# A change to a kernel

A Trainium2 kernel in raw Bass. Each change is traced through the code before it is run; then its result is given, and at the end why.

## The inputs

From the reference program:

~~~python
kernel_name = 'mk_prb_d4_jaxref_r8_eeb7b3'
~~~

The reference program's inputs, by name, type and shape:

~~~text
L0_attn_x: float32 [2, 1024, 128]
L0_attn_W_in: float32 [128, 384]
L0_attn_b_in: float32 [384]
L0_attn_k0: float32 [1, 128, 128]
L0_attn_k1: float32 [1, 128, 128]
L0_attn_gamma: float32 [128]
L0_attn_beta: float32 [128]
L0_attn_W_out: float32 [128, 128]
L0_attn_b_out: float32 [128]
L0_ffn_router_w: float32 [64, 128]
L0_ffn_e_bias: float32 [64]
L0_ffn_Wg: float32 [64, 128, 64]
L0_ffn_Wu: float32 [64, 128, 64]
L0_ffn_Wd: float32 [64, 64, 128]
L0_ffn_SWg: float32 [128, 128]
L0_ffn_SWu: float32 [128, 128]
L0_ffn_SWd: float32 [128, 128]
L1_attn_Wq: float32 [128, 1024]
L1_attn_Wk: float32 [128, 1024]
L1_attn_Wv: float32 [128, 1024]
L1_attn_Wo: float32 [1024, 128]
L1_ffn_w_gate: float32 [352, 128]
L1_ffn_w_up: float32 [352, 128]
L1_ffn_w_down: float32 [128, 352]
L2_attn_wq_sem: float32 [128, 64]
L2_attn_wk_sem: float32 [128, 64]
L2_attn_wq_geo: float32 [128, 64]
L2_attn_wk_geo: float32 [128, 64]
L2_attn_wv: float32 [128, 128]
L2_attn_wo: float32 [128, 128]
L2_attn_k_sem_null: float32 [64]
L2_attn_k_geo_null: float32 [64]
L2_attn_v_null: float32 [128]
L2_ffn_router_w: float32 [128, 8]
L2_ffn_router_b: float32 [8]
L2_ffn_routed_w1: float32 [8, 128, 64]
L2_ffn_routed_w3: float32 [8, 128, 64]
L2_ffn_routed_w2: float32 [8, 64, 128]
L2_ffn_shared_w1: float32 [2, 128, 64]
L2_ffn_shared_w3: float32 [2, 128, 64]
L2_ffn_shared_w2: float32 [2, 64, 128]
L3_attn_W_Q: float32 [128, 128]
L3_attn_W_K: float32 [128, 128]
L3_attn_W_V: float32 [128, 128]
L3_attn_W_o: float32 [128, 128]
L3_ffn_sg_w: float32 [256, 128]
L3_ffn_su_w: float32 [256, 128]
L3_ffn_sd_w: float32 [128, 256]
L3_ffn_router_w: float32 [8, 128]
L3_ffn_routing_bias: float32 [8]
L3_ffn_wg: float32 [8, 256, 128]
L3_ffn_wu: float32 [8, 256, 128]
L3_ffn_wd: float32 [8, 128, 256]
~~~

## The kernel

This version passes the check below. Parts that the changes do not touch are left out, as marked.

~~~python
from contextlib import ExitStack
import concourse.bass as bass
import numpy as np
from concourse import mybir
F32 = mybir.dt.float32
BF16 = mybir.dt.bfloat16
ALU = mybir.AluOpType
ACT = mybir.ActivationFunctionType
AX = mybir.AxisListType
P = 128
BATCH, SEQ = 2, 1024
TOK = BATCH * SEQ
TILES = TOK // P
GRP = 512
GROUPS = TOK // GRP
HEADS = 16
EPS = 1e-5
MASKED = -1e30
CBLK = 32
CWIN = 128
CPAD = CWIN - CBLK
TAPS = 128
NBLK = SEQ // CBLK
def dram_view(ap, offset, dims):
    return bass.AP(tensor=ap.tensor, offset=offset, ap=dims)
class Chip:
    def __init__(self, nc, ctx, dram):
        self.nc, self.ctx, self.dram = nc, ctx, dram
        self.taken = []
        def resident(name, shape):
            return ctx.enter_context(nc.sbuf_tensor(name, shape, F32))
        self.x = resident("x_tokens", [P, TILES, P])
        self.xn = resident("xn_tokens", [P, TILES, P])
        self.xnT = resident("xn_channels", [P, TOK])
        self.y = resident("y_channels", [P, TOK])
        self.ident = resident("identity", [P, P])
    def scope(self):
        return Scope(self)
    def semaphore(self, name):
        self.taken.append(self.nc.alloc_semaphore(name))
        return self.taken[-1]
    def clear_semaphores(self):
        self.nc.clear_and_free_semaphores(self.taken)
        self.nc.all_engine_barrier()
        self.taken = []
class Scope:
    def __init__(self, chip):
        self.chip, self.nc = chip, chip.nc
    def __enter__(self):
        self.ctx = ExitStack()
        self.ctx.__enter__()
        return self
    def __exit__(self, *exc):
        return self.ctx.__exit__(*exc)
    def sb(self, name, shape, dt=F32):
        return self.ctx.enter_context(self.nc.sbuf_tensor(f"{name}_sb", shape, dt))
    def ps(self, name, shape, dt=F32):
        return self.ctx.enter_context(self.nc.psum_tensor(name, shape, dt))
    def sem(self, name):
        return self.chip.semaphore(name)
    def block(self):
        return self.ctx.enter_context(self.nc.Block())
def over_last(ap, n):
    return ap.unsqueeze(len(ap.shape)).to_broadcast(list(ap.shape) + [n])
def stage_load(c):
    nc = c.nc
    with c.scope() as s:
        loaded = s.sem("ld_loaded")
        block = s.block()
        @block.sync
        def _(sp):
            sp.dma_start(c.x[:, :, :], c.dram["x"].rearrange("(t p) d -> p t d", p=P)).then_inc(loaded, 16)
            sp.dma_start(c.ident[:, :], c.dram["ident"]).then_inc(loaded, 16)
            sp.wait_ge(loaded, 32)
def norm_steps(nc, dve, step_done, src, dst, scratch, stat):
    count = [0]
    def link(ins):
        count[0] += 1
        ins.then_inc(step_done, 1)
        dve.wait_ge(step_done, count[0])
    def before_root():
        link(nc.vector.tensor_reduce(out=stat[:, 0, :], in_=src, op=ALU.add, axis=AX.X))
        link(nc.vector.tensor_scalar(stat[:, 1, :], stat[:, 0, :], 1.0 / P, None, ALU.mult))
        link(nc.vector.tensor_tensor(dst, src, over_last(stat[:, 1, :], P), ALU.subtract))
        link(nc.vector.tensor_tensor(scratch, dst, dst, ALU.mult))
        link(nc.vector.tensor_reduce(out=stat[:, 2, :], in_=scratch, op=ALU.add, axis=AX.X))
        return nc.vector.tensor_scalar(stat[:, 3, :], stat[:, 2, :], 1.0 / P, EPS, ALU.mult, ALU.add)
    def after_root():
        link(nc.vector.reciprocal(stat[:, 5, :], stat[:, 4, :]))
        return nc.vector.tensor_tensor(dst, dst, over_last(stat[:, 5, :], P), ALU.mult)
# ... lines 91 to 101 left out
        def _(dve):
            before_root, after_root = norm_steps(nc, dve, step_done, c.x[:, :, :], c.xn[:, :, :], scratch[:, :, :], stat)
            before_root().then_inc(var_ready, 1)
            dve.wait_ge(root_ready, 1)
            after_root().then_inc(xn_ready, 1)
            for g in range(1, GROUPS, 2):
                dve.wait_ge(turned, g + 1)
                nc.vector.tensor_copy(c.xnT[:, g * GRP:(g + 1) * GRP], tp[g][:, :])
        @block.scalar
        def _(act):
            act.wait_ge(var_ready, 1)
            nc.scalar.activation(stat[:, 4, :], stat[:, 3, :], ACT.Sqrt).then_inc(root_ready, 1)
            for g in range(0, GROUPS, 2):
                act.wait_ge(turned, g + 1)
                nc.scalar.activation(c.xnT[:, g * GRP:(g + 1) * GRP], tp[g][:, :], ACT.Copy)
        @block.tensor
        def _(pe):
            pe.wait_ge(xn_ready, 1)
            for t in range(TILES):
                g, k = divmod(t, GRP // P)
                ins = nc.tensor.transpose(tp[g][:, k * P:(k + 1) * P], c.xn[:, t, :], c.ident[:, :])
                if k == GRP // P - 1:
                    ins.then_inc(turned, 1)
# ... lines 125 to 131 left out
        def _(pe):
            for t in range(TILES):
                g, k = divmod(t, GRP // P)
                ins = nc.tensor.transpose(tp[g][:, k, :], c.y[:, t * P:(t + 1) * P], c.ident[:, :])
                if k == GRP // P - 1:
                    ins.then_inc(turned, 1)
        @block.vector
        def _(dve):
            if also_xn:
                nc.vector.tensor_tensor(c.x[:, :, :], c.x[:, :, :], c.xn[:, :, :], ALU.add).then_inc(res_added, 1)
                dve.wait_ge(res_added, 1)
            per = GRP // P
            for g in range(GROUPS):
                dve.wait_ge(turned, g + 1)
                nc.vector.tensor_tensor(c.x[:, g * per:(g + 1) * per, :], tp[g][:, :, :],
                                        c.x[:, g * per:(g + 1) * per, :], ALU.add)
def stage_store(c):
    nc = c.nc
    with c.scope() as s:
        stored = s.sem("st_stored")
        block = s.block()
        @block.sync
        def _(sp):
            sp.dma_start(c.dram["out"].rearrange("(t p) d -> p t d", p=P), c.x[:, :, :]).then_inc(stored, 16)
            sp.wait_ge(stored, 16)
def stage_conv_branch(c):
    nc = c.nc
    with c.scope() as s:
# ... lines 160 to 184 left out
        GATES = slice(CPAD, P)
        CH = 8
        BLKS = BATCH * NBLK
        Q3 = slice(96, 128)
        @block.sync
        def _(sp):
            for i, taps in enumerate(("k0T", "k1T")):
                k = c.dram[taps]
                sp.dma_start(toep[i][:, :, :], dram_view(k, (2 * CBLK - 1) * P, [[P, P], [-P, CBLK], [1, P]])).then_inc(taps_in[i], 16)
                if i == 1:
                    sp.wait_ge(conv_done[0], P // 8)
                sp.dma_start(tail[:, :, :], dram_view(k, (CBLK - 1) * P, [[P, CBLK], [-P, CBLK], [1, P]])).then_inc(taps_in[i], 16)
# ... lines 197 to 308 left out
def rank_below(nc, link, score, lower, work, rank):
    earlier, equal = work
    shape = [P, TILES, 8, 8]
    of_j = score.unsqueeze(2).to_broadcast(shape)
    of_i = score.unsqueeze(3).to_broadcast(shape)
    link(nc.vector.tensor_tensor(equal, of_j, of_i, ALU.is_equal))
    link(nc.vector.tensor_tensor(equal, equal, lower.unsqueeze(1).to_broadcast(shape), ALU.mult))
    link(nc.vector.tensor_tensor(earlier, of_j, of_i, ALU.is_gt))
    link(nc.vector.tensor_tensor(earlier, earlier, equal, ALU.add))
    link(nc.vector.tensor_reduce(out=rank, in_=earlier, op=ALU.add, axis=AX.X))
def store_rows(sp, c, rows, shares, experts, copies, shared_rows, wait_rows, stored):
    n = 0
    for k in range(copies):
        sp.dma_start(rows.rearrange("(e k) n -> e k n", k=copies)[0:experts, k, :], shares).then_inc(stored, 16)
        n += 16
    sp.dma_start(rows[experts * copies:experts * copies + shared_rows, :], c.dram["ones"][0:shared_rows, :]).then_inc(stored, 16)
    n += 16
    sp.wait_ge(stored, n)
def stage_route_top2(c, tag, softmax, copies, rows):
    nc = c.nc
    E = 8
# ... lines 330 to 347 left out
        def _(sp):
            sp.dma_start(w[:, :], c.dram[f"{tag}_w"]).then_inc(loaded, 16)
            sp.dma_start(bias[:, :], c.dram[f"{tag}_b"].to_broadcast([P, E])).then_inc(loaded, 16)
            sp.dma_start(lower[:, :, :], c.dram["lower"].to_broadcast([P, E, E])).then_inc(loaded, 16)
            sp.wait_ge(rows_ready, GROUPS)
            store_rows(sp, c, rows, shares[:, :], E, copies, 2 * copies if copies == 1 else copies, None, stored)
# ... lines 354 to 368 left out
            def link(ins):
                count[0] += 1
                ins.then_inc(step_done, 1)
                dve.wait_ge(step_done, count[0])
# ... lines 373 to 393 left out
        def _(act):
            act.wait_ge(act_in, 1)
            if softmax:
                nc.scalar.activation(share[:, :, :], share[:, :, :], ACT.Exp).then_inc(act_out, 1)
            else:
                nc.scalar.activation(score[:, :, :], logit[:, :, :], ACT.Sigmoid).then_inc(act_out, 1)
def stage_route_grouped(c, rows):
    nc = c.nc
    E, G = 64, 8
    M = E // G
# ... lines 404 to 424 left out
        def _(sp):
            sp.dma_start(w[:, :], c.dram["r0_w"]).then_inc(loaded, 16)
            sp.dma_start(bias[:, :], c.dram["r0_b"].to_broadcast([P, E])).then_inc(loaded, 16)
            sp.dma_start(lower[:, :, :], c.dram["lower"].to_broadcast([P, G, G])).then_inc(loaded, 16)
            sp.wait_ge(rows_ready, GROUPS)
            store_rows(sp, c, rows, shares[:, :], E, 1, 2, None, stored)
# ... lines 431 to 445 left out
        def _(act):
            for i in range(2):
                act.wait_ge(logits_ready, i + 1)
                half = slice(i * TILES // 2, (i + 1) * TILES // 2)
                nc.scalar.activation(score[:, half, :], pl[i][:, :, :], ACT.Sigmoid).then_inc(scores_ready, 1)
# ... lines 451 to 453 left out
            def link(ins):
                count[0] += 1
                ins.then_inc(step_done, 1)
                dve.wait_ge(step_done, count[0])
# ... lines 458 to 495 left out
def stage_experts(c, tag, weights, rows, chunks):
    nc = c.nc
    HB = 2
    with c.scope() as s:
# ... lines 500 to 514 left out
        SET = HB * GROUPS
        half = P // 2
        def unit(k, par, g):
            return (k * HB + par) * GROUPS + g
# ... lines 519 to 546 left out
            def gate_up(k, par, g):
                n = unit(k, par, g)
                if g == 0:
                    pe.wait_ge(gu_in[par], 16 * (k + 1))
                pe.wait_ge(prod_done, n + 1)
                cols = c.xnT[:, g * GRP:(g + 1) * GRP]
                nc.tensor.matmul(gate[g % 2][:, :], w_gu[par][:, 0:P], cols, start=True, stop=True)
                nc.tensor.matmul(up[g % 2][:, :], w_gu[par][:, P:2 * P], cols, start=True, stop=True).then_inc(gu_done, 1)
            def project(k, par, g, last=False):
                n = unit(k, par, g)
                if g == 0:
                    pe.wait_ge(dn_in[par], 16 * (k + 1))
                pe.wait_ge(hidden_done, n + 3)
                nc.tensor.matmul(down[g][:, :], w_dn[par][:, :], hidden[par][:, g * GRP:(g + 1) * GRP],
                                 start=False, stop=last, skip_group_check=True).then_inc(down_done, 1)
# ... lines 562 to 578 left out
        def over_units(eng, step):
            with eng.Fori(0, chunks // HB) as k:
                for par in range(HB):
                    for g in range(GROUPS):
                        step(k, par, g)
            if chunks % HB:
                for g in range(GROUPS):
                    step(chunks // HB, 0, g)
        @block.scalar
        def _(act):
            def step(k, par, g):
                act.wait_ge(gu_done, unit(k, par, g) + 1)
                nc.scalar.activation(silu[g % 2][:, :], gate[g % 2][:, :], ACT.Silu).then_inc(silu_done, 1)
            over_units(act, step)
            act.wait_ge(down_done, SET + chunks * GROUPS)
            for g in range(0, GROUPS, 2):
                nc.scalar.activation(hidden[0][:, g * GRP:(g + 1) * GRP], down[g][:, :], ACT.Copy).then_inc(silu_done, 1)
# ... lines 596 to 599 left out
            def step(k, par, g):
                n = unit(k, par, g)
                dve.wait_ge(silu_done, n + 1)
                dve.wait_ge(hidden_done, n + 1)
                nc.vector.tensor_tensor(prod[g % 2][:, :], up[g % 2][:, :], silu[g % 2][:, :], ALU.mult).then_inc(prod_done, 1)
# ... lines 605 to 616 left out
            def step(k, par, g):
                n = unit(k, par, g)
                if g == 0:
                    pool.wait_ge(share_in[par], 32 * (k + 1))
                pool.wait_ge(prod_done, n + 3)
                pool.wait_ge(down_done, n + 1)
                cols = slice(g * GRP, (g + 1) * GRP)
                nc.gpsimd.tensor_tensor(hidden[par][:, cols], prod[g % 2][:, :], share[par][:, cols], ALU.mult).then_inc(hidden_done, 1)
            over_units(pool, step)
F32R = mybir.dt.float32r
HI, MID, LO = range(3)
Q_PARTS = (HI, HI, HI, MID, MID, LO)
K_PARTS = (HI, MID, LO, HI, MID, HI)
class Heads:
    def __init__(self, nc, tag, width, null):
        self.tag, self.width, self.null = tag, width, null
        self.small = width == 8
        self.together = 4 if self.small else 1
        self.out_rows = 32 if self.small else width + 1
        self.keys = SEQ + null
        self.part = BF16 if self.small else F32R
        self.rows = 6 * width if self.small else 3 * width
        self.moved = BF16 if self.small else F32
        if self.small:
            self.q = nc.dram_tensor(f"{tag}_q_parts", (HEADS, self.rows, BATCH, SEQ), self.moved, kind="Internal").ap()
            self.k = nc.dram_tensor(f"{tag}_k_parts", (HEADS, self.rows, BATCH, self.keys), self.moved, kind="Internal").ap()
        self.v = nc.dram_tensor(f"{tag}_v_rows", (P, HEADS, TILES, self.out_rows), F32, kind="Internal").ap()
        self.o = nc.dram_tensor(f"{tag}_sums", (HEADS * self.out_rows, TOK), F32, kind="Internal").ap()
        self.inv = nc.dram_tensor(f"{tag}_inverse", (HEADS, TOK), F32, kind="Internal").ap()
# ... lines 646 to 669 left out
        @block.sync
        def _(sp):
            for n in names:
                sp.dma_start(w[n][:, :], c.dram[f"{tag}_{n}"]).then_inc(loaded, 16)
            if rope:
                sp.dma_start(cos[:, :], c.dram["cos"]).then_inc(loaded, 16)
                sp.dma_start(sin[:, :], c.dram["sin"]).then_inc(loaded, 16)
                for b in range(BATCH):
                    with nc.allow_non_contiguous_dma(reason="the null key is a column"):
                        sp.dma_start(full["k"][:, b, SEQ:SEQ + 1], c.dram[f"{tag}_k_null"]).then_inc(loaded, 16)
            n = 0
            for i, (name, parts, rows) in enumerate((("q", Q_PARTS, h.q), ("k", K_PARTS, h.k))):
                for sem, p in ((hi_done, HI), (mid_done, MID), (lo_done, LO)):
                    sp.wait_ge(sem, i + 1)
                    for k in range(6):
                        if parts[k] == p:
                            for b in range(BATCH):
                                dst = rows[:, k * h.width:(k + 1) * h.width, b, :]
                                sp.dma_start(dst, part[name][p][:, b, :]).then_inc(stored, 16)
                                n += 16
            sp.wait_ge(v_copied, TILES)
            sp.wait_ge(v_filled, 2)
            sp.dma_start(h.v, v[:, :, :, :]).then_inc(stored, 16)
            sp.wait_ge(stored, n + 16)
        @block.gpsimd
        def _(pool):
            nc.gpsimd.memset(v[:, :, :, h.width + 1:], 0.0).then_inc(v_filled, 1)
            nc.gpsimd.memset(v[:, :, :, h.width:h.width + 1], 1.0).then_inc(v_filled, 1)
        @block.tensor
        def _(pe):
            pe.wait_ge(loaded, 16 * (len(names) + (4 if rope else 0)))
            for i, (name, g) in enumerate(order):
                if i >= 2:
                    pe.wait_ge(copied, i - 1)
                cols = c.xnT[:, g * GRP:(g + 1) * GRP]
                if rope:
                    nc.tensor.matmul(pt[i % 2][:, :], w[f"w{name}_turn"][:, :], cols, start=True, stop=True)
                nc.tensor.matmul(pq[i % 2][:, :], w[f"w{name}"][:, :], cols, start=True, stop=True).then_inc(projected, 1)
            for t in range(TILES):
                if t >= 4:
                    pe.wait_ge(v_copied, t - 3)
                nc.tensor.matmul(pv[t % 4][:, :], c.xnT[:, t * P:(t + 1) * P], w["wv"][:, :], start=True, stop=True).then_inc(v_done, 1)
        @block.vector
        def _(dve):
            count = [0]
            def link(ins):
                count[0] += 1
                ins.then_inc(step_done, 1)
                dve.wait_ge(step_done, count[0])
            if rope:
                dve.wait_ge(loaded, 16 * (len(names) + 4))
            for i, (name, g) in enumerate(order):
                dve.wait_ge(projected, i + 1)
                b, at = g // per, (g % per) * GRP
                dst = full[name][:, b, at:at + GRP]
                if rope:
                    if i:
                        dve.wait_ge(copied, i)
                    link(nc.vector.tensor_tensor(turned[:, :], pt[i % 2][:, :], sin[:, at:at + GRP], ALU.mult))
                    link(nc.vector.tensor_tensor(dst, pq[i % 2][:, :], cos[:, at:at + GRP], ALU.mult))
                    nc.vector.tensor_tensor(dst, dst, turned[:, :], ALU.add).then_inc(copied, 1)
                else:
                    nc.vector.tensor_copy(dst, pq[i % 2][:, :]).then_inc(copied, 1)
            for i, name in enumerate("qk"):
                dve.wait_ge(hi_done, i + 1)
                nc.vector.tensor_tensor(rest[name][:, :, :], full[name][:, :, :], part[name][HI][:, :, :], ALU.subtract).then_inc(rest_done, 1)
            for i, name in enumerate("qk"):
                dve.wait_ge(mid_done, i + 1)
                nc.vector.tensor_tensor(part[name][LO][:, :, :], rest[name][:, :, :], part[name][MID][:, :, :], ALU.subtract).then_inc(lo_done, 1)
        @block.scalar
        def _(act):
            for i, name in enumerate("qk"):
                act.wait_ge(copied, (i + 1) * GROUPS)
                nc.scalar.activation(part[name][HI][:, :, :], full[name][:, :, :], ACT.Copy).then_inc(hi_done, 1)
            for i, name in enumerate("qk"):
                act.wait_ge(rest_done, i + 1)
                nc.scalar.activation(part[name][MID][:, :, :], rest[name][:, :, :], ACT.Copy).then_inc(mid_done, 1)
            for t in range(TILES):
                act.wait_ge(v_done, t + 1)
                nc.scalar.activation(v[:, :, t, 0:h.width], pv[t % 4][:, :].rearrange("p (a d) -> p a d", d=h.width),
                                     ACT.Copy).then_inc(v_copied, 1)
def stage_project_v(c, h, w_v):
    nc, tag, W = c.nc, h.tag, h.width
    with c.scope() as s:
        wv = [s.sb(f"{tag}_wv{i}", [P, GRP]) for i in range(2)]
        v = s.sb(f"{tag}_v", [P, HEADS, TILES, h.out_rows])
        bank = [s.ps(f"{tag}_bank{i}", [P, GRP]) for i in range(4)]
        wv_in = s.sem(f"{tag}_wv_in")
        v_done, v_copied, v_filled, v_stored = (s.sem(f"{tag}_{n}") for n in ("v_done", "v_copied", "v_filled", "v_stored"))
        block = s.block()
        @block.sync
        def _(sp):
            for i in range(2):
                sp.dma_start(wv[i][:, :], w_v[:, i * GRP:(i + 1) * GRP]).then_inc(wv_in, 16)
            sp.wait_ge(v_filled, 1)
            for b in range(BATCH):
                half = slice(b * TILES // BATCH, (b + 1) * TILES // BATCH)
                sp.wait_ge(v_copied, 2 * half.stop)
                sp.dma_start(h.v[:, :, half, :], v[:, :, half, :]).then_inc(v_stored, 16)
            sp.wait_ge(v_stored, 16 * BATCH)
        @block.tensor
        def _(pe):
            pe.wait_ge(wv_in, 32)
            for n in range(2 * TILES):
                t, i = divmod(n, 2)
                if n >= 4:
                    pe.wait_ge(v_copied, n - 3)
                nc.tensor.matmul(bank[n % 4][:, :], c.xnT[:, t * P:(t + 1) * P], wv[i][:, :], start=True, stop=True).then_inc(v_done, 1)
        @block.scalar
        def _(act):
            half = HEADS // 2
            for n in range(2 * TILES):
                t, i = divmod(n, 2)
                act.wait_ge(v_done, n + 1)
                nc.scalar.activation(v[:, i * half:(i + 1) * half, t, 0:W],
                                     bank[n % 4][:, :].rearrange("p (a d) -> p a d", d=W), ACT.Copy).then_inc(v_copied, 1)
        @block.gpsimd
        def _(pool):
            nc.gpsimd.memset(v[:, :, :, W:W + 1], 1.0).then_inc(v_filled, 1)
def stage_attend(c, h, scale, w_qk=None):
    nc, tag, G, W = c.nc, h.tag, h.together, h.width
    units = HEADS // G * BATCH
    KT = SEQ // P
    HT = GRP // P
    NULL = KT
    steps = []
    for half in range(2):
        steps += [(half, NULL)] * h.null + [(half, t) for t in range((half + 1) * HT)]
    NS = len(steps)
    H0 = sum(1 for half, _ in steps if half == 0)
    slots = [(st, g) for st, (_, t) in enumerate(steps) for g in range(1 if t == NULL else G)]
    NSLOT = len(slots)
    slot_end = [max(n for n, (s_, _) in enumerate(slots) if s_ == st) + 1 for st in range(NS)]
    trials = [] if h.small else [("project", x, part) for part in range(2) for x in "qk"]
    NPR = len(trials)
    for half in range(2):
        trials += [("max", g, t, part) for g in range(G) for t in range(half * HT, (half + 1) * HT) for part in range(half + 1)]
        trials += [("null", half)] * h.null + [("turn", half)]
    NT_ALL = len(trials)
    turn_at = [trials.index(("turn", half)) for half in range(2)]
    RING = 3
    LAG = 1 if G > 1 else 2
    E_RING = LAG + 2
    if h.small:
        terms, max_row, max_term, lead = [97], 96, 0, 96
    else:
        terms, max_row, max_term, lead = [P, 96], W, 1, P
    NT = len(terms)
    PADK = 32 * h.null
    with c.scope() as s:
        w = None if h.small else s.sb(f"{tag}_w", [P, 4 * W])
        q = [s.sb(f"{tag}_q{i}", [P, NT, 2, G, GRP], h.part) for i in range(2)]
        k = [s.sb(f"{tag}_k{i}", [P, NT, G, SEQ + PADK], h.part) for i in range(2)]
        v = [s.sb(f"{tag}_vv{i}", [P, G, KT, h.out_rows]) for i in range(2)]
        v_null = [s.sb(f"{tag}_vn{i}", [P, G, h.out_rows]) for i in range(2)] if h.null else None
        e = [s.sb(f"{tag}_e{i}", [P, G, GRP]) for i in range(E_RING)]
        neg_max = [s.sb(f"{tag}_neg_max{i}", [P, G * HT]) for i in range(2)]
        neg_max2 = s.sb(f"{tag}_neg_max2", [P, G * HT])
        max_rows = [s.sb(f"{tag}_max_rows{i}", [G * HT, P], h.part) for i in range(2)]
        out_sb = s.sb(f"{tag}_out", [P, 2, GRP])
        mark = s.sb(f"{tag}_mark", [1, 8])
        above = s.sb(f"{tag}_above", [P, P])
        below = s.sb(f"{tag}_below", [P, P])
        above_b, below_b, ident_b = (s.sb(f"{tag}_{n}", [P, P], BF16) for n in ("above_b", "below_b", "ident_b"))
        ps = [s.ps(f"{tag}_ps{i}", [P, GRP]) for i in range(RING)]
        pm = [s.ps(f"{tag}_pm{i}", [P, GRP]) for i in range(RING)]
        po = [s.ps(f"{tag}_po{i}", [P, GRP]) for i in range(2)]
        OUT = slice(0, P if h.small else W + 1)
        consts_in, filled, masks_ready = s.sem(f"{tag}_consts"), s.sem(f"{tag}_filled"), s.sem(f"{tag}_masks")
        zero = s.sb(f"{tag}_zero", [P, 1])
        FILLS = 7 + 5 * h.null
        qk_in = [[s.sem(f"{tag}_qk_in{b}{g}") for g in range(G)] for b in range(2)]
        v_in = [s.sem(f"{tag}_v_in{b}") for b in range(2)]
        w_in, hi_done, k_doubled = (s.sem(f"{tag}_{n}") for n in ("w_in", "hi_done", "k_doubled"))
        scored, exp_done, weighed = s.sem(f"{tag}_scored"), s.sem(f"{tag}_exp"), s.sem(f"{tag}_weighed")
        trial, trial_read = s.sem(f"{tag}_trial"), s.sem(f"{tag}_trial_read")
        max_ready, max_in = s.sem(f"{tag}_max_ready"), [s.sem(f"{tag}_max_in{i}") for i in range(2)]
        out_copied = [s.sem(f"{tag}_out_copied{i}") for i in range(2)]
        out_stored = [s.sem(f"{tag}_out_stored{i}") for i in range(2)]
        block = s.block()
        last = units // 2 - 1
        def freed(u, n, total, ring):
            before = n - ring if n >= ring else max(m for m in range(total) if m % ring == n) - total
            return u * total + before + 1 + ring
        def trials_by(n):
            start, end = (0.18, 1.1) if h.small else (0.1, 1.1)
            return max(0, min(NT_ALL, int((n + 1 - start * NSLOT) / ((end - start) * NSLOT) * NT_ALL + 0.999)))
        assert trials_by(NSLOT - G) > turn_at[0] and trials_by(NSLOT + slot_end[H0 - 1] - 1) == NT_ALL
        @block.sync
        def _(sp):
            sp.dma_start(above[:, :], c.dram["mask_above"]).then_inc(consts_in, 16)
            sp.dma_start(below[:, :], c.dram["mask_below"]).then_inc(consts_in, 16)
            sp.wait_ge(filled, FILLS)
            def load_qk(i, b):
                for g in range(G):
                    head = bass.ds(i * G + g, 1)
                    sp.dma_start(q[b][0:h.rows, 0, :, g, :], h.q[head, :, b, :].rearrange("g r (x n) -> (g r) x n", x=2)).then_inc(qk_in[b][g], 16)
                    sp.dma_start(k[b][0:h.rows, 0, g, 0:h.keys], h.k[head, :, b, :].rearrange("g r n -> (g r) n")).then_inc(qk_in[b][g], 16)
            def load_w(i):
                sp.dma_start(w[:, :], w_qk[bass.ds(i, 1), :, :].rearrange("a d n -> (a d) n")).then_inc(w_in, 16)
            def load_v(i, b):
                src = h.v[:, bass.ds(i * G, G), b * KT:(b + 1) * KT, :]
                sp.dma_start(v[b][:, :, :, :], src).then_inc(v_in[b], 16)
                if h.null:
                    for g in range(G):
                        sp.dma_start(v_null[b][32 * g:32 * g + 1, g, :],
                                     c.dram[f"{tag}_v_null"][:, bass.ds(i * G + g, 1), :].rearrange("o g r -> o (g r)")).then_inc(v_in[b], 16)
            def put_max(i, b, half):
                sp.wait_ge(trial_read, RING + NT_ALL * (2 * i + b) + turn_at[half] + 1)
                dst = q[b][max_row:max_row + 1, max_term, half, :, :].rearrange("o g n -> o (g n)")
                sp.dma_start(dst.bitcast(h.moved), max_rows[half][:, :].bitcast(h.moved)).then_inc(max_in[half], 16)
            def store(i, b, half):
                sp.wait_ge(out_copied[half], 2 * i + b + 2)
                at = b * SEQ + half * GRP
                sp.dma_start(h.o[bass.ds((i * G) * h.out_rows, OUT.stop), at:at + GRP], out_sb[OUT, half, :]).then_inc(out_stored[half], 16)
            def unit(i, b, is_last):
                u = 2 * i + b
                put_max(i, b, 1)
                if not h.small and b == 0 and not is_last:
                    sp.wait_ge(trial, NT_ALL * (u + 1) + NPR)
                    load_w(i + 1)
                store(i, b, 0)
                if not (is_last and b == 1):
                    put_max(*((i + 1, 0) if b else (i, 1)), 0)
                if not is_last:
                    if h.small:
                        sp.wait_ge(scored, NSLOT * (u + 1))
                        load_qk(i + 1, b)
                    sp.wait_ge(weighed, E_RING + NS * (u + 1))
                    load_v(i + 1, b)
                store(i, b, 1)
            if not h.small:
                load_w(0)
            for b in range(2):
                if h.small:
                    load_qk(0, b)
                load_v(0, b)
            put_max(0, 0, 0)
            with sp.Fori(0, last) as i:
                for b in range(2):
                    unit(i, b, False)
            for b in range(2):
                unit(last, b, True)
            for half in range(2):
                sp.wait_ge(out_stored[half], 16 * (units + 1))
        QK_LOADS, V_LOADS = 32, 16 * (1 + G * h.null)
        @block.gpsimd
        def _(pool):
            fills = [(zero[:, :], 0.0)]
            for b in range(2):
                if h.small:
                    fills += [(q[b][:, 0, :, :, :], 0.0), (k[b][0:96, 0, :, :], 0.0), (k[b][96:97, 0, :, 0:h.keys], 1.0)]
                else:
                    fills += [(q[b][W:96, 1, :, :, :], 0.0), (k[b][W:96, 1, :, :], 0.0), (k[b][W:W + 1, 1, :, :], 1.0)]
                if h.null:
                    fills += [(k[b][96:97, 0, :, h.keys:], 0.0), (v_null[b][:, :, :], 0.0)]
            if h.null:
                fills += [(mark[:, 7:8], 0.0)]
            for n, (rows, value) in enumerate(fills):
                nc.gpsimd.memset(rows if h.small or rows.dtype == F32 else rows.bitcast(F32), value).then_inc(filled, 1)
                pool.wait_ge(filled, n + 1)
            def double_k(i, b):
                pool.wait_ge(hi_done, (2 * i + b + 1) * NPR)
                hi = k[b][0:W, 0, 0, :].bitcast(F32)
                nc.gpsimd.tensor_tensor(k[b][0:W, 1, 0, :], hi, zero[0:W, :].to_broadcast([W, SEQ]), ALU.add).then_inc(k_doubled, 1)
            if not h.small:
                with pool.Fori(0, units // 2) as i:
                    for b in range(2):
                        double_k(i, b)
        @block.tensor
        def _(pe):
            def try_max(i, b, n):
                u = 2 * i + b
                bank = pm[n % RING]
                kind, *of = trials[n]
                if h.small and kind == "max" and of[1:] == [0, 0]:
                    pe.wait_ge(qk_in[b][of[0]], QK_LOADS * (i + 1))
                if n == 0 and NPR and b == 0:
                    pe.wait_ge(w_in, 16 * (i + 1))
                if n == NPR > 0:
                    pe.wait_ge(trial_read, RING + u * NT_ALL + NPR)
                pe.wait_ge(trial_read, freed(u, n, NT_ALL, RING))
                if kind == "project":
                    x, part = of
                    at = 0 if x == "q" else 2 * W
                    first = b * SEQ + part * GRP
                    ins = nc.tensor.matmul(bank[:, :], w[:, at:at + 2 * W], c.xnT[:, first:first + GRP], start=True, stop=True)
                elif kind == "max":
                    g, t, part = of
                    lhs = q[b][0:lead, 0, t // HT, g, t % HT * P:(t % HT + 1) * P]
                    lo, hi = part * GRP, min((part + 1) * GRP, (t + 1) * P)
                    diag = hi == (t + 1) * P
                    ins = nc.tensor.matmul(bank[:, 0:hi - lo], lhs, k[b][0:lead, 0, g, lo:hi], start=True, stop=not diag)
                    if diag:
                        ins = nc.tensor.matmul(bank[:, t * P - lo:hi - lo], ident_b[:, :], above_b[:, :], start=False, stop=True)
                elif kind == "null":
                    for at in range(G * HT):
                        g, t = divmod(at, HT)
                        ins = nc.tensor.matmul(bank[:, at:at + 1], q[b][0:lead, 0, of[0], g, t * P:(t + 1) * P],
                                               k[b][0:lead, 0, g, SEQ:SEQ + 1], start=True, stop=True)
                else:
                    half, = of
                    if half:
                        pe.wait_ge(max_ready, u + 1)
                    else:
                        pe.wait_ge(trial_read, RING + u * NT_ALL + n)
                    ins = nc.tensor.transpose(bank[0:G * HT, 0:P], neg_max[half][:, :], c.ident[:, :])
                ins.then_inc(trial, 1)
            def score(i, b, n):
                u = 2 * i + b
                st, g = slots[n]
                half, t = steps[st]
                bank = ps[n % RING]
                if g == 0 and st in (0, H0):
                    pe.wait_ge(max_in[st == H0], 16 * (u + 1))
                if n == 0:
                    if not h.small:
                        pe.wait_ge(k_doubled, u + 1)
                pe.wait_ge(exp_done, freed(u, n, NSLOT, RING))
                first = half * GRP
                if t == NULL:
                    for a in range(G):
                        ins = nc.tensor.matmul(bank[32 * a:32 * a + 32, :], k[b][0:terms[0], 0, a, SEQ:SEQ + PADK],
                                               q[b][0:terms[0], 0, half, a, :], start=True, stop=True)
                else:
                    lo = max(first, t * P)
                    diag = lo == t * P
                    for m in range(NT):
                        ins = nc.tensor.matmul(bank[:, lo - first:], k[b][0:terms[m], m, g, t * P:(t + 1) * P],
                                               q[b][0:terms[m], m, half, g, lo - first:], start=m == 0, stop=m == NT - 1 and not diag)
                    if diag:
                        ins = nc.tensor.matmul(bank[:, lo - first:lo - first + P], ident_b[:, :], below_b[:, :], start=False, stop=True)
                ins.then_inc(scored, 1)
            def weigh(i, b, st):
                u = 2 * i + b
                half, t = steps[st]
                if st == 0:
                    pe.wait_ge(v_in[b], V_LOADS * (i + 1))
                if st in (0, H0):
                    pe.wait_ge(out_copied[half], u + 1)
                if st + LAG >= NS or slot_end[st + LAG] - RING < slot_end[st]:
                    pe.wait_ge(exp_done, RING + u * NSLOT + slot_end[st])
                lo = 0 if t == NULL else max(0, t * P - half * GRP)
                for g in range(G):
                    lhs = v_null[b][:, g, :] if t == NULL else v[b][:, g, t, :]
                    ins = nc.tensor.matmul(po[half][g * h.out_rows:(g + 1) * h.out_rows, lo:], lhs,
                                           e[st % E_RING][:, 0 if t == NULL else g, lo:], start=st in (0, H0),
                                           stop=st in (H0 - 1, NS - 1), skip_group_check=True)
                ins.then_inc(weighed, 1)
            def unit(i, b, before, after):
                done, own = 0, trials_by(NSLOT - 1) if before else NT_ALL
                for n, (st, g) in enumerate(slots):
                    score(i, b, n)
                    while own < trials_by(NSLOT + n):
                        try_max(i, b, own)
                        own += 1
                    while after and done < trials_by(n):
                        try_max(*after, done)
                        done += 1
                    if n + 1 == slot_end[st]:
                        if st >= LAG:
                            weigh(i, b, st - LAG)
                        elif before:
                            weigh(*before, NS - LAG + st)
                assert own == NT_ALL
            pe.wait_ge(filled, FILLS)
            pe.wait_ge(masks_ready, 3)
            for n in range(NT_ALL):
                try_max(0, 0, n)
            unit(0, 0, None, (0, 1))
            with pe.Fori(0, last) as i:
                unit(i, 1, (i, 0), (i + 1, 0))
                unit(i + 1, 0, (i, 1), (i + 1, 1))
            unit(last, 1, (last, 0), None)
            for st in range(NS - LAG, NS):
                weigh(last, 1, st)
        @block.scalar
        def _(act):
            for n, (sem, free) in enumerate(((exp_done, RING), (weighed, E_RING), (trial_read, RING), (out_copied[0], 1),
                                             (out_stored[0], 16), (out_stored[1], 16))):
                nc.scalar.activation(mark[:, n:n + 1], c.ident[0:1, 0:1], ACT.Copy).then_inc(sem, free)
            def split(i, b, n):
                _, x, part = trials[n]
                act.wait_ge(trial, (2 * i + b) * NT_ALL + n + 1)
                dst = q[b][:, 0, part, 0, :] if x == "q" else k[b][:, 0, 0, part * GRP:(part + 1) * GRP]
                nc.scalar.activation(dst, pm[n % RING][:, :], ACT.Copy).then_inc(hi_done, 1)
            def unit(i, b, after):
                u = 2 * i + b
                done = 0
                for n, (st, g) in enumerate(slots):
                    half, t = steps[st]
                    if n == 0 or slots[n - 1][0] != st:
                        act.wait_ge(weighed, freed(u, st, NS, E_RING))
                    act.wait_ge(scored, u * NSLOT + n + 1)
                    lo = 0 if t == NULL else max(0, t * P - half * GRP)
                    nc.scalar.activation(e[st % E_RING][:, g, lo:], ps[n % RING][:, lo:], ACT.Exp, scale=scale).then_inc(exp_done, 1)
                    while after and done < min(NPR, trials_by(n)):
                        split(*after, done)
                        done += 1
                    if n + 1 == slot_end[H0 + LAG]:
                        act.wait_ge(weighed, E_RING + u * NS + H0)
                        act.wait_ge(out_stored[0], 16 * (u + 1))
                        nc.scalar.activation(out_sb[OUT, 0, :], po[0][OUT, :], ACT.Copy).then_inc(out_copied[0], 1)
            for n in range(NPR):
                split(0, 0, n)
            with act.Fori(0, last) as i:
                unit(i, 0, (i, 1))
                unit(i, 1, (i + 1, 0))
            unit(last, 0, (last, 1))
            unit(last, 1, None)
        @block.vector
        def _(dve):
            dve.wait_ge(consts_in, 32)
            nc.vector.tensor_copy(above_b[:, :], above[:, :]).then_inc(masks_ready, 1)
            nc.vector.tensor_copy(below_b[:, :], below[:, :]).then_inc(masks_ready, 1)
            nc.vector.tensor_copy(ident_b[:, :], c.ident[:, :]).then_inc(masks_ready, 1)
            nc.vector.memset(mark[:, 6:7], 0.0).then_inc(out_copied[1], 1)
            def reduce(i, b, before):
                u = 2 * i + b
                if before:
                    copy_out(*before)
                for n, (kind, *of) in enumerate(trials):
                    bank = pm[n % RING]
                    if kind == "project":
                        x, part = of
                        cols = slice(part * GRP, (part + 1) * GRP)
                        dve.wait_ge(hi_done, u * NPR + n + 1)
                        if x == "q":
                            nc.vector.tensor_tensor(q[b][0:W, 1, part, 0, :], bank[0:W, :], q[b][0:W, 0, part, 0, :].bitcast(F32), ALU.subtract).then_inc(trial_read, 1)
                        else:
                            nc.vector.tensor_tensor(k[b][W:P, 0, 0, cols], bank[W:P, :], k[b][W:P, 0, 0, cols].bitcast(F32), ALU.subtract).then_inc(trial_read, 1)
                        continue
                    if kind == "max":
                        g, t, part = of
                        hi = min((part + 1) * GRP, (t + 1) * P) - part * GRP
                        at = g * HT + t % HT
                        dst = (neg_max2 if part else neg_max[t // HT])[:, at:at + 1]
                        dve.wait_ge(trial, u * NT_ALL + n + 1)
                        nc.vector.tensor_reduce(out=dst, in_=bank[:, 0:hi], op=ALU.max, axis=AX.X, negate=True).then_inc(trial_read, 1)
                    elif kind == "null":
                        most = neg_max[of[0]]
                        dve.wait_ge(trial, u * NT_ALL + n + 1)
                        dve.wait_ge(trial_read, RING + u * NT_ALL + n)
                        nc.vector.scalar_tensor_tensor(out=most[:, :], in0=bank[:, 0:G * HT], scalar=-1.0, in1=most[:, :],
                                                       op0=ALU.mult, op1=ALU.min).then_inc(trial_read, 1)
                    else:
                        half, = of
                        if half:
                            dve.wait_ge(trial_read, RING + u * NT_ALL + n)
                            nc.vector.tensor_tensor(neg_max[1][:, :], neg_max[1][:, :], neg_max2[:, :], ALU.min).then_inc(max_ready, 1)
                        dve.wait_ge(trial, u * NT_ALL + n + 1)
                        if not (isinstance(u, int) and u == 0):
                            dve.wait_ge(max_in[half], 16 * u)
                        nc.vector.tensor_copy(max_rows[half][:, :], bank[0:G * HT, 0:P]).then_inc(trial_read, 1)
            def copy_out(i, b):
                u = 2 * i + b
                dve.wait_ge(weighed, E_RING + NS * (u + 1))
                dve.wait_ge(out_stored[1], 16 * (u + 1))
                nc.vector.tensor_copy(out_sb[OUT, 1, :], po[1][OUT, :]).then_inc(out_copied[1], 1)
            for b in range(2):
                reduce(0, b, None)
            with dve.Fori(0, last) as i:
                for b in range(2):
                    reduce(i + 1, b, (i, b))
            for b in range(2):
                copy_out(last, b)
def stage_attention_out(c, h, w_out):
    nc, tag = c.nc, h.tag
    chunks = HEADS * h.width // P
    per = HEADS // chunks
    with c.scope() as s:
        den = s.sb(f"{tag}_den", [P, HEADS * TOK // P])
        w = [s.sb(f"{tag}_wo{i}", [P, P]) for i in range(2)]
        num = [s.sb(f"{tag}_num{i}", [P, TOK]) for i in range(2)]
        inv = [s.sb(f"{tag}_inv{i}", [P, TOK]) for i in range(2)]
        po = [s.ps(f"{tag}_pout{g}", [P, GRP]) for g in range(GROUPS)]
        den_in, den_done, den_stored = s.sem(f"{tag}_den_in"), s.sem(f"{tag}_den_done"), s.sem(f"{tag}_den_st")
        loaded, divided, used = [s.sem(f"{tag}_oin{i}") for i in range(2)], s.sem(f"{tag}_divided"), s.sem(f"{tag}_used")
        block = s.block()
        parts = P // HEADS
        width = TOK // parts
        @block.sync
        def _(sp):
            src = dram_view(h.o, h.width * TOK, [[h.out_rows * TOK, HEADS], [width, parts], [1, width]])
            sp.dma_start(den[:, :], src).then_inc(den_in, 16)
            sp.wait_ge(den_done, 1)
            sp.dma_start(h.inv.rearrange("a (k n) -> a k n", k=parts), den[:, :]).then_inc(den_stored, 16)
            sp.wait_ge(den_stored, 16)
            for k in range(chunks):
                if k >= 2:
                    sp.wait_ge(used, k - 1)
                sp.dma_start(w[k % 2][:, :], w_out[k * P:(k + 1) * P, :]).then_inc(loaded[k % 2], 16)
                src = dram_view(h.o, k * per * h.out_rows * TOK, [[h.out_rows * TOK, per], [TOK, h.width], [1, TOK]])
                sp.dma_start(num[k % 2][:, :], src).then_inc(loaded[k % 2], 16)
                src = dram_view(h.inv, k * per * TOK, [[TOK, per], [0, h.width], [1, TOK]])
                sp.dma_start(inv[k % 2][:, :], src).then_inc(loaded[k % 2], 16)
        @block.vector
        def _(dve):
            dve.wait_ge(den_in, 16)
            nc.vector.reciprocal(den[:, :], den[:, :]).then_inc(den_done, 1)
            for k in range(chunks):
                dve.wait_ge(loaded[k % 2], 48 * (k // 2 + 1))
                nc.vector.tensor_tensor(num[k % 2][:, :], num[k % 2][:, :], inv[k % 2][:, :], ALU.mult).then_inc(divided, 1)
            dve.wait_ge(used, chunks)
            for g in range(1, GROUPS, 2):
                nc.vector.tensor_copy(c.y[:, g * GRP:(g + 1) * GRP], po[g][:, :])
        @block.scalar
        def _(act):
            act.wait_ge(used, chunks)
            for g in range(0, GROUPS, 2):
                nc.scalar.activation(c.y[:, g * GRP:(g + 1) * GRP], po[g][:, :], ACT.Copy)
        @block.tensor
        def _(pe):
            for k in range(chunks):
                pe.wait_ge(divided, k + 1)
                for g in range(GROUPS):
                    ins = nc.tensor.matmul(po[g][:, :], w[k % 2][:, :], num[k % 2][:, g * GRP:(g + 1) * GRP],
                                           start=k == 0, stop=k == chunks - 1)
                ins.then_inc(used, 1)
BLOCK = 16
HIDDEN = 352
def fp4_round(nc, link, src, sign, wait_sign, mag, level, above, stat, dst):
    v = nc.vector
    largest, inverse, half = (stat[:, i, :] for i in range(3))
    link(v.scalar_tensor_tensor(out=mag, in0=src, scalar=-1.0, in1=src, op0=ALU.mult, op1=ALU.max))
    link(v.tensor_reduce(out=largest, in_=mag, op=ALU.max, axis=AX.X))
    link(v.tensor_scalar(largest, largest, 1.0 / 6.0, 1e-12, ALU.mult, ALU.max))
    link(v.reciprocal(inverse, largest))
    link(v.tensor_scalar(half, largest, 0.5, None, ALU.mult))
    link(v.tensor_tensor(mag, mag, over_last(inverse, BLOCK), ALU.mult))
    link(v.tensor_scalar(level, mag, 5.0, 2.0, ALU.is_gt, ALU.mult))
    for step in (3.5, 2.5):
        link(v.scalar_tensor_tensor(out=level, in0=mag, scalar=step, in1=level, op0=ALU.is_gt, op1=ALU.add))
    link(v.tensor_scalar(above, mag, 1.75, None, ALU.is_gt))
    link(v.scalar_tensor_tensor(out=level, in0=level, scalar=2.0, in1=above, op0=ALU.mult, op1=ALU.add))
    for step in (1.25, 0.75, 0.25):
        link(v.scalar_tensor_tensor(out=level, in0=mag, scalar=step, in1=level, op0=ALU.is_gt, op1=ALU.add))
    link(v.tensor_tensor(level, level, over_last(half, BLOCK), ALU.mult))
    wait_sign()
    return v.tensor_tensor(dst, level, sign, ALU.mult)
def stage_fp4_ffn(c, w_gate_up, w_down):
    nc = c.nc
    with c.scope() as s:
        BT = GRP // P
        rows = 3 * P
        xq = s.sb("f4_xq", [P, TILES, P])
        xqT = s.sb("f4_xqT", [P, TOK])
        w_rows = s.sb("f4_w_rows", [P, 6, P])
        wd_rows = s.sb("f4_wd_rows", [P, HIDDEN])
        wT = s.sb("f4_wT", [P, 2, rows])
        wdT = s.sb("f4_wdT", [P, 3, P])
        hid = [s.sb(f"f4_hid{i}", [P, BT, HIDDEN]) for i in range(2)]
        hq = [s.sb(f"f4_hq{i}", [P, BT, HIDDEN]) for i in range(2)]
        hqT = s.sb("f4_hqT", [P, 3, GRP])
        silu = [s.sb(f"f4_silu{i}", [P, HIDDEN]) for i in range(2)]
        size = TILES * P
        sign, mag, level, above = (s.sb(f"f4_{n}", [P, size]) for n in ("sign", "mag", "level", "above"))
        stat = s.sb("f4_stat", [P, 3, size // BLOCK])
        gate = [s.ps(f"f4_pg{i}", [P, HIDDEN]) for i in range(2)]
        up = [s.ps(f"f4_pu{i}", [P, HIDDEN]) for i in range(2)]
        pt = [s.ps(f"f4_pt{i}", [P, GRP]) for i in range(3)]
        po = s.ps("f4_po", [P, GRP])
        loaded, step_done, signed = s.sem("f4_loaded"), s.sem("f4_step"), s.sem("f4_signed")
        rounded, turned, placed = s.sem("f4_rounded"), s.sem("f4_turned"), s.sem("f4_placed")
        gu_done, silu_done, prod_done = s.sem("f4_gu_done"), s.sem("f4_silu_done"), s.sem("f4_prod_done")
        h_turned, h_placed, down_done, added = s.sem("f4_h_turned"), s.sem("f4_h_placed"), s.sem("f4_down"), s.sem("f4_added")
        block = s.block()
        chunk = [(0, P), (P, P), (2 * P, HIDDEN - 2 * P)]
        def blocks(ap):
            return ap.rearrange("p (k m) -> p k m", m=BLOCK)
        jobs = [(c.xn[:, :, :].rearrange("p t d -> p (t d)"), xq[:, :, :].rearrange("p t d -> p (t d)")),
                (w_rows[:, :, :].rearrange("p t d -> p (t d)"), w_rows[:, :, :].rearrange("p t d -> p (t d)")),
                (wd_rows[:, :], wd_rows[:, :])]
        jobs += [(hid[g % 2][:, :, :].rearrange("p t d -> p (t d)"), hq[g % 2][:, :, :].rearrange("p t d -> p (t d)"))
                 for g in range(GROUPS)]
        @block.sync
        def _(sp):
            sp.dma_start(w_rows[:, :, :], w_gate_up.rearrange("(t p) d -> p t d", p=P)).then_inc(loaded, 16)
            sp.dma_start(wd_rows[:, :], w_down).then_inc(loaded, 16)
        @block.vector
        def _(dve):
            count = [0]
            def link(ins):
                count[0] += 1
                ins.then_inc(step_done, 1)
                dve.wait_ge(step_done, count[0])
            def job(j):
                src, dst = jobs[j]
                n = src.shape[1]
                fp4_round(nc, link, blocks(src), blocks(sign[:, 0:n]), lambda: dve.wait_ge(signed, j + 1),
                          blocks(mag[:, 0:n]), blocks(level[:, 0:n]), blocks(above[:, 0:n]),
                          stat[:, :, 0:n // BLOCK], blocks(dst)).then_inc(rounded, 1)
            def gated(g):
                if g >= 2:
                    dve.wait_ge(rounded, 3 + g - 1)
                for t in range(g * BT, (g + 1) * BT):
                    dve.wait_ge(silu_done, t + 1)
                    nc.vector.tensor_tensor(hid[g % 2][:, t % BT, :], up[t % 2][:, :], silu[t % 2][:, :], ALU.mult).then_inc(prod_done, 1)
            job(0)
            dve.wait_ge(loaded, 32)
            job(1)
            job(2)
            gated(0)
            for g in range(GROUPS):
                dve.wait_ge(prod_done, (g + 1) * BT)
                if g >= 2:
                    dve.wait_ge(h_turned, 3 * (g - 1))
                job(3 + g)
                if g + 1 < GROUPS:
# ... lines 1279 to 1284 left out
            def signs(j):
                if j >= 1:
                    act.wait_ge(rounded, j)
                src, _ = jobs[j]
                if j >= 3:
                    act.wait_ge(prod_done, (j - 2) * BT)
                nc.scalar.activation(sign[:, 0:src.shape[1]], src, ACT.Sign).then_inc(signed, 1)
# ... lines 1292 to 1304 left out
            def silus(g):
                for t in range(g * BT, (g + 1) * BT):
                    act.wait_ge(gu_done, t + 1)
                    nc.scalar.activation(silu[t % 2][:, :], gate[t % 2][:, :], ACT.Silu).then_inc(silu_done, 1)
# ... lines 1309 to 1338 left out
            def gate_ups(g):
                for t in range(g * BT, (g + 1) * BT):
                    if t >= 2:
                        pe.wait_ge(prod_done, t - 1)
                    tile = xqT[:, t * P:(t + 1) * P]
                    nc.tensor.matmul(gate[t % 2][:, :], tile, wT[:, 0, 0:HIDDEN], start=True, stop=True)
                    nc.tensor.matmul(up[t % 2][:, :], tile, wT[:, 1, 0:HIDDEN], start=True, stop=True).then_inc(gu_done, 1)
# ... lines 1346 to 1362 left out
def build(nc, dram):
    with ExitStack() as ctx:
        c = Chip(nc, ctx, dram)
        def share_rows(tag, chunks):
            return nc.dram_tensor(f"{tag}_shares", (2 * chunks, TOK), F32, kind="Internal").ap()
        def experts(layer, rows):
            stage_experts(c, f"e{layer}", dram[f"e{layer}_w"], rows, dram[f"e{layer}_w"].shape[0])
# ... lines 1370 to 1427 left out
    def pairs(w):
        return w.reshape(-1, 2, P, P // 2).transpose(0, 2, 1, 3).reshape(-1, P, P)
    def joined(gate, up, down):
        return np.concatenate([gate, up, down], 2)
# ... lines 1432 to 1434 left out
    def twice(w):
        w = w.reshape(P, HEADS, -1).transpose(1, 0, 2)
        return [w, w]
# ... lines 1438 to 1442 left out
    def heads(sem, geo):
        return np.concatenate([sem.reshape(-1, HEADS, 4), geo.reshape(-1, HEADS, 4)], 2).reshape(-1, P)
    def partner(geo):
        return geo.reshape(-1, HEADS, 2, 2)[:, :, ::-1].reshape(-1, HEADS * 4)
# ... lines 1447 to 1464 left out
    def hidden_rows(w):
        return w.reshape(-1, P, P).transpose(0, 2, 1)
    def down_columns(w):
        return w.reshape(-1, P, 2, P).transpose(0, 2, 3, 1).reshape(-1, P, P)
# ... lines 1469 to 1472 left out
def kernel(**inputs):
    import concourse.bacc as bacc
    from concourse.bass_utils import run_bass_kernel_spmd
    nc = bacc.Bacc("TRN2", target_bir_lowering=False, num_devices=1)
    arrays = laid_out({n: np.asarray(v) for n, v in inputs.items()})
    dram = {n: nc.dram_tensor(f"in_{n}", v.shape, mybir.dt.from_np(v.dtype), kind="ExternalInput").ap()
            for n, v in arrays.items()}
    dram["out"] = nc.dram_tensor("out", (TOK, P), F32, kind="ExternalOutput").ap()
    build(nc, dram)
    result = run_bass_kernel_spmd(nc, [{f"in_{n}": v for n, v in arrays.items()}], core_ids=[0])
    return result.results[0]["out"].reshape(BATCH, SEQ, P)
~~~

## The check

Each version is built for the chip and then run in the instruction-level simulator with its race detector on. The run must end, and the outputs must be finite and agree with the reference within bounds. A version can fail by a data race, a semaphore race, a deadlock, NaN or inf, wrong values, a read of memory that it has not written, or a refusal by the build. The simulator fills memory that was never written with NaN and refuses most reads of bytes that still belong to an earlier tile.

## Change 1, to the kernel above

~~~diff
--- before.py
+++ after.py
@@ -852,7 +852,7 @@
             before = n - ring if n >= ring else max(m for m in range(total) if m % ring == n) - total
             return u * total + before + 1 + ring
         def trials_by(n):
-            start, end = (0.18, 1.1) if h.small else (0.1, 1.1)
+            start, end = (0.18, 1.1) if h.small else (0.0, 0.8)
             return max(0, min(NT_ALL, int((n + 1 - start * NSLOT) / ((end - start) * NSLOT) * NT_ALL + 0.999)))
         assert trials_by(NSLOT - G) > turn_at[0] and trials_by(NSLOT + slot_end[H0 - 1] - 1) == NT_ALL
         @block.sync
~~~

### Trace

1. The diff has one hunk. In `trials_by`, the non-small pair `(start, end)` goes from `(0.1, 1.1)` to `(0.0, 0.8)`. No buffer, bank or semaphore is renamed. It alters the slot at which PE issues each `try_max` (banks `pm[0..2]`, `trial`, `trial_read`, `w_in`) and ACT each `split` (`hi_done`). `h.small` keeps its numbers.

2. Sizes for the non-small case. `stage_project_v` covers 2 x 512 columns for 16 heads, so W=64. `double_k` broadcasts against `[W, SEQ]`, so PADK=0 and null=0. G=1, HT=4, KT=8, hence NS=NSLOT=12, H0=4, LAG=2, E_RING=4, RING=3. Trials: 0-3 project, 4-7 max, 8 turn, 9-16 max, 17 turn. So NT_ALL=18, NPR=4 and `turn_at`=[8,17]. `units`=32 and `last`=15. The calls in `build` are left out; the non-small branches are written for this case.

3. `trials_by` by hand. Before: int(1.5(n-0.2)+0.999) gives n=0:0, 1:2, 2:3, 3:5, 4:6, 11:17, 12:18. After: int(1.875(n+1)+0.999) gives n=0:2, 1:4, 2:6, 3:8, 4:10, 6:14, 8:17, 9 and up:18.

4. Does the build's assertion still hold? `trials_by(NSLOT - G)` is `trials_by(11)`=18 > 8, and `trials_by(12 + 4 - 1)`=18=NT_ALL. It holds. In `unit`, `own` starts at 18, so the `own` loop is empty and `assert own == NT_ALL` passes. All 18 trials of the next unit now fall within the current unit.

5. PE order inside a slot: `score(i, b, n)`, then `try_max(*after, done)` while `done < trials_by(n)`, then `weigh`. For st 0 and 1 that weigh is `weigh(*before, NS - LAG + st)`, the previous unit's steps 10 and 11. After the change, slot 0 issues trials 0, 1 and then weigh 10; slot 1 issues trials 2, 3 and then weigh 11.

6. What does trial 3 wait for? `pe.wait_ge(trial_read, freed(u, n, NT_ALL, RING))`: for n=3, before=0, so the threshold is 18U+4 for trial unit U. ACT's first loop seeds 3 and each earlier unit gives 18, so one read of unit U itself is needed: DVE's subtract for trial 0. Trials 0, 1, 2 need 18U+1, +2, +3, which are reads of unit U-1 only.

7. First trip, PE `unit(0, 0, None, (0, 1))`, U=1. DVE runs `reduce(0, 1, None)`, with no `copy_out`. ACT splits trials 0, 1 after exp 0 and trials 2, 3 after exp 1; its `weighed` waits for st 0-3 are met by the seed of 4. Trial 3 therefore gets its read. Trial 4 at slot 2 waits for 3+18+4=25, reached by the four subtracts. No block here.

8. Next trip, PE loop i=0: `unit(i, 1, (i, 0), (i + 1, 0))`, so u=1, U=2. DVE enters `reduce(i + 1, b, (i, b))` with b=0, and its first act is `copy_out(0, 0)`: `dve.wait_ge(weighed, E_RING + NS * (u + 1))` = 4+12 = 16. ACT seeds 4, so all twelve weighs of unit 0 must have completed.

9. PE has run weighs 0-9 of unit 0 during unit 0 (`weigh(i, b, st - LAG)`, st up to 11), so `weighed`=14. Slot 0 of unit 1 adds weigh 10: 15. Slot 1 then reaches trial 3 before weigh 11, and waits for `trial_read` >= 18*2+4 = 40.

10. Can another engine lift `trial_read` to 40? After units 0 and 1 it is 3+36=39. The 40th increment is the first subtract of U=2, which follows `copy_out` in DVE's program. DVE waits for `weighed` 16; the sixteenth increment is PE's weigh 11, behind the blocked wait. Only ACT's seed and PE's `ins.then_inc(weighed, 1)` raise `weighed`; only ACT's seed and DVE raise `trial_read`. The cycle is closed.

11. Was the order free of this before? Then slot 1 issued only trials 0, 1 and slot 2 trial 2; trial 3 came at slot 3, after weigh 11 at slot 1. So `copy_out` could finish first, which shows the old start fraction carried this order.

12. Other places: ACT's `min(NPR, trials_by(n))` moves its splits to slots 0 and 1, matching PE's issue, after exps that do not depend on the blocked weigh in those slots. No memory address changes, and the existing `trial` and `trial_read` waits still guard the `pm` banks. Nothing here precedes the cycle.

13. Forecast: PE and DVE wait on each other for ever in the first loop trip of the non-small attention, at PE unit 1, slot 1, trial 3. It depends on program order and counts, not timing, so it holds on every schedule. A race or wrong value would need the run to get past it.

Verdict before the run: it deadlocks (chance of passing: 3 in 100).

### Result

The version deadlocked.

~~~text
DeadlockException: Deadlock detected!
simulate(): machine quiescent with 11 timeline(s) still parked — deadlock:
  Core 0: PE waits for DVE, DVE waits for PE.
  The program has branches, so an instruction said to be still to come may never run.
  Core 0: PE is stuck at I-2701 (Matmult, kernel.py:956): a1_trial_read (Sem124) is 39 and must be >= 40. DVE I-3535 (TensorTensor, kernel.py:1098) would add 1, but comes 3 instructions after I-3523, where DVE is stuck; 35 more instructions would add to it.
  Core 0: DVE is stuck at I-3523 (RegisterAlu, just before kernel.py:1128): a1_weighed (Sem122) is 15 and must be >= 16. PE I-2687 (Matmult, kernel.py:1015) adds 1 on each pass of its loop, and PE is stuck in that loop at I-2701; 37 more instructions would add to it.
  Core 0: SP is stuck at I-13346 (FusedRegOps, just before kernel.py:872): a1_weighed (Sem122) is 15 and must be >= 16. PE I-2687 (Matmult, kernel.py:1015) adds 1 on each pass of its loop, and PE is stuck in that loop at I-2701; 37 more instructions would add to it.
  Core 0: ACT is stuck at I-3277 (Activation, kernel.py:1055): a1_trial (Sem123) is 39 and must be >= 40. PE I-2677 (Matmult, kernel.py:956) adds 1 on each pass of its loop, and PE is stuck in that loop at I-2701; 35 more instructions would 
~~~

## Trying a fix

Step 10 found this cycle: PE's wait for `a1_trial_read` 39 to reach 40 precedes the weigh that DVE's `a1_weighed` 15 needs. The repair must put `weigh(*before, NS - LAG + st)` ahead of the slot's trials; moving it keeps the new fractions.

~~~diff
--- before.py
+++ after.py
@@ -1021,4 +1021,6 @@
                 for n, (st, g) in enumerate(slots):
                     score(i, b, n)
+                    if before and st < LAG and n + 1 == slot_end[st]:
+                        weigh(*before, NS - LAG + st)
                     while own < trials_by(NSLOT + n):
                         try_max(i, b, own)
@@ -1027,9 +1029,6 @@
                         try_max(*after, done)
                         done += 1
-                    if n + 1 == slot_end[st]:
-                        if st >= LAG:
-                            weigh(i, b, st - LAG)
-                        elif before:
-                            weigh(*before, NS - LAG + st)
+                    if n + 1 == slot_end[st] and st >= LAG:
+                        weigh(i, b, st - LAG)
                 assert own == NT_ALL
             pe.wait_ge(filled, FILLS)
~~~

Weigh 11 now brings `weighed` to 16 before trial 3 waits, so `copy_out` and the first subtract can run. The moved weighs wait only for the previous unit's exponentials, which ACT reaches before the current splits. The small case also moves its last weigh ahead of trials, which its exponentials do not need. The number of weighs and their order among themselves stay the same. The remaining risk is an ordering hidden behind the first deadlock, such as `w_in` or `max_in`; counts suggest neither closes a cycle. Chance of passing: 90 in 100.

The patched version passed the check.

The pass confirms that weighs 10 and 11 ahead of the slot's trials cure the deadlock with (0.0, 0.8) kept; the patched version was not run on a chip. That the repair must put the weigh ahead of all of the slot's trials is too strong: by the counts it was enough that weigh 11 precedes trial 3. The patch orders slot 0's weigh 10 ahead of trials 0 and 1, weigh 11 ahead of trial 2, and the small case's last weigh ahead of trials without need. Trials 0 and 1 now follow weigh 10, and trials 2 and 3 follow weigh 11. No run tested the slots separately.

## Why change 1 failed

The rule comes from the code: an engine meets its waits in program order, so a wait must not stand ahead of an instruction on which its own increment depends. Before the change, the later issue of trial 3, in slot 3, kept it behind weigh 11. A chip would hang too (not run): the Trainium skill's page on debugging hangs names unsatisfiable semaphore waits as a cause.

The trace in hindsight. Steps 5, 6 and 8 to 10 decided it and hold. Step 11 credits the old start fraction alone: (0.0, 1.1) would give `trials_by(1)` = int(2.73+0.999) = 3 and (0.1, 0.8) int(1.71+0.999) = 2, and either leaves trial 3 after weigh 11, so it took both new numbers. Step 2 inferred W=64 and NT_ALL=18 with `build` left out; the message's counts agree with NT_ALL=18 and NS=12, and do not test W. Step 12's claim that ACT reaches its splits is borne out: ACT was stuck at the split of trial 3. The deadlocked run could not test step 12's remark on the `pm` banks beyond the hang; the patched version, which leaves the `trial` and `trial_read` waits as they were, passed with the race detector on.

To carry over. When work is issued earlier on one engine, recompute at each moved wait which increment meets it, and check whether that increment's engine first waits, directly or through other engines, for something now placed behind the moved wait.
